# A change to a kernel

A Trainium2 kernel in raw Bass. Each change is traced through the code before it is run; then its result is given, and at the end why.

## The inputs

From the reference program:

~~~python
kernel_name = 'mk_decoder_preln_d1_seqx_r4_db1b48'
~~~

The reference program's inputs, by name, type and shape:

~~~text
x: float32 [4, 1024, 256]
ctx_1024: float32 [4, 77, 256]
L0_attn_Wq: float32 [256, 256]
L0_attn_Wk: float32 [256, 256]
L0_attn_Wv: float32 [256, 256]
L0_attn_Wo: float32 [256, 256]
L0_ffn_W_exp: float32 [256, 1024]
L0_ffn_b_exp: float32 [1024]
L0_ffn_up_weights: float32 [10, 512, 2, 2]
L0_ffn_up_bias: float32 [1024]
L0_ffn_down_weights: float32 [10, 512, 2, 2]
L0_ffn_W_con: float32 [1024, 256]
L0_ffn_b_con: float32 [256]
L0_ffn_down_bias: float32 [256]
~~~

## The kernel

This version passes the check below. Parts that the changes do not touch are left out, as marked.

~~~python
from contextlib import ExitStack
import concourse.bass as bass
from concourse import mybir
F32 = mybir.dt.float32
BF16 = mybir.dt.bfloat16
ALU = mybir.AluOpType
ACT = mybir.ActivationFunctionType
AX = mybir.AxisListType
P = 128
B, L, D = 4, 1024, 256
NH, HD = 16, 16
S = 77
HID = 1024
KD = D // P
TT = L // P
HALF = 512
HT = HID // P
NG = 4
GH = NH // NG
PARTS = 3
Q_PART = [0, 0, 0, 1, 1, 2]
K_PART = [0, 1, 2, 0, 1, 0]
STACK = len(Q_PART) * HD
LN_EPS, Z_EPS = 1e-5, 1e-5
W_BLK = 16
CB = L // W_BLK
T = S + W_BLK - 1
BIG = 1e30
N_STAGE = 10
DC = D + 1
def attention_steps():
    return [(g, qc, kt) for g in range(NG) for qc in range(L // HALF) for kt in range((qc + 1) * HALF // P)]
def norm_units(kind, b):
    return ([("stats", kind, b, i) for i in range(4)] + [("variance", kind, b), ("rstd", kind, b)]
            + [("normal", kind, b, i) for i in range(4)])
def make_plan():
    ns = len(attention_steps())
    pace = 38
    front = lambda b: norm_units("x", b) + [("turn_x", b, i) for i in range(4)] + [("qk", b, i) for i in range(8)]
    back = lambda b: norm_units("student", b) + [("turn_s", b, i) for i in range(4)] + [("dist", b, i) for i in range(2)]
    values = lambda b: [("value", b, i) for i in range(TT // 2)]
    plan = [("context", b) for b in range(B)] + [("w_exp", i) for i in range(4)]
    plan += front(0) + values(0) + [("scores", 0, 0)]
    for b in range(B):
        fill = (back(b - 1) if b else []) + (front(b + 1) if b + 1 < B else [])
        done = 0
        for n in range(ns):
            if n + 1 < ns:
                plan.append(("scores", b, n + 1))
            plan.append(("products", b, n))
            upto = min(len(fill), max(0, (n - 1) * pace // (ns - 4)))
            plan += fill[done:upto]
            done = max(done, upto)
        assert done == len(fill)
        if b + 1 < B:
            plan += values(b + 1) + [("scores", b + 1, 0)]
        plan += [("wo", b, i) for i in range(TT // 2)]
    plan += back(B - 1)
    plan += [("w1", i) for i in range(4)] + [("warp",)]
    def ready(b):
        return ([("along", b, i) for i in range(TT // 2)] + norm_units("ffn", b)
                + [("turn_f", b, i) for i in range(4)])
    plan += ready(0)
    for b in range(B):
        plan += [("hidden", b, 0, m) for m in range(HT)]
        more = ready(b + 1) if b + 1 < B else []
        for m in range(HT):
            plan.append(("hidden", b, 1, m))
            plan += more[m * len(more) // HT:(m + 1) * len(more) // HT]
        plan += [("out", b, i) for i in range(TT // 2)]
    return plan
ITEM_KINDS = ("context", "w_exp", "turn_x", "qk", "value", "wo", "turn_s", "dist", "w1", "along", "turn_f", "out")
def layer(nc, x, ctx_in, Wq, Wk, Wv, Wo, W_exp, b_exp, up_w, up_b, down_w, W_con, b_con, down_b, out):
    steps = attention_steps()
    NS = len(steps)
    diag = [n for n, (g, qc, kt) in enumerate(steps) if kt * P >= qc * HALF]
    last_of = [n for n, (g, qc, kt) in enumerate(steps) if (kt + 1) * P == (qc + 1) * HALF]
    NO = len(last_of)
    def span(n):
        g, qc, kt = steps[n]
        q0 = max(qc * HALF, kt * P)
        return q0, (qc + 1) * HALF - q0
    plan = make_plan()
    item_of = {u: k for k, u in enumerate(u for u in plan if u[0] in ITEM_KINDS)}
    norm_of = {u[1:3]: k for k, u in enumerate(u for u in plan if u[0] == "variance")}
    def made(*unit):
        return item_of[unit] + 1
    def bank(*unit):
        return item_of[unit] % 2
    qk_dram = nc.dram_tensor("qk_parts", (B, 2, PARTS, D, L), BF16, kind="Internal").ap()
    dist_dram = nc.dram_tensor("dist", (B, S, L), F32, kind="Internal").ap()
    path_dram = nc.dram_tensor("path", (B, S, L), F32, kind="Internal").ap()
    mix_dram = nc.dram_tensor("mix", (HID, DC), F32, kind="Internal").ap()
    with ExitStack() as ctx:
        def sb(name, shape, dt=F32):
            return ctx.enter_context(nc.sbuf_tensor(name, shape, dt))
        def sem(name):
            return ctx.enter_context(nc.semaphore(name))
        X = sb("X", [P, B, TT, D])
        CTX = sb("CTX", [S, B, D])
        CTXT = sb("CTXT", [P, B, KD, S])
        AA = sb("AA", [S, B])
        IDENT = sb("IDENT", [P, P])
        ONES = sb("ONES", [P, S])
        MASK = sb("MASK", [P, P])
        WQKV = sb("WQKV", [P, KD, 3 * D])
        WOP = sb("WOP", [P, 2, D])
        BIAS = sb("BIAS", [P, D])
        BIAS2 = sb("BIAS2", [P, D])
        UPB = sb("UPB", [P, HT])
        BEFF = sb("BEFF", [P, HT])
        BEXP = sb("BEXP", [P, 8])
        ZT = sb("ZT", [P, HALF // 32])
        MIXA = sb("MIXA", [P, 8, DC])
        MIXT = sb("MIXT", [P, 4, DC])
        W1R = sb("W1R", [P, 8, DC])
        W2E = sb("W2E", [P, HT, DC])
        COEF = sb("COEF", [P, 2 * N_STAGE, 4, 4])
        STATS = sb("STATS", [P, TT, 6])
        MV = sb("MV", [P, TT, 2])
        VE = sb("VE", [P, TT])
        SD = sb("SD", [P, TT])
        RS = sb("RS", [P, TT])
        CORNER = sb("CORNER", [P, 1])
        START = sb("START", [P, 1])
        MIN2 = sb("MIN2", [P, CB])
        MOVE = sb("MOVE", [P, CB + 1])
        ENTER = sb("ENTER", [P, CB])
        XN = sb("XN", [P, TT, D])
        XNT = sb("XNT", [P, KD, L])
        ARENA = sb("ARENA", [P, ARENA_WORDS])
        at = [0]
        def view(words, dt=F32):
            a = ARENA[:, at[0]:at[0] + words]
            at[0] += words
            assert at[0] <= ARENA_WORDS, at[0]
            return a if dt == F32 else a.bitcast(dt)
        QP = view(2 * 2 * PARTS * L // 2, BF16).rearrange("p (m s c t) -> p m s c t", m=2, s=2, c=PARTS)
        at[0] = 0
        SNT = view(KD * L).rearrange("p (k t) -> p k t", k=KD)
        SQT = view(KD * L).rearrange("p (k t) -> p k t", k=KD)
        DSQ = view(L)
        DN = view(L)
        QST = view(2 * GH * L // 2, BF16).rearrange("p (u j t) -> p u j t", u=2, j=GH)
        KST = view(2 * GH * L // 2, BF16).rearrange("p (u j t) -> p u j t", u=2, j=GH)
        V1 = view(TT * NH * 32).rearrange("p (t h e) -> p t h e", t=TT, h=NH)
        A = view(2 * GH * HALF).rearrange("p (u j q) -> p u j q", u=2, j=GH)
        ONT = view(2 * L).rearrange("p (g t) -> p g t", g=2)
        TR = view(HALF).rearrange("p (t e) -> p t e", e=32)
        TB = view(2 * HALF).rearrange("p (q t e) -> p q t e", q=2, e=32)
        R1 = view(HALF)
        WE = A
        at[0] = 0
        DSK = view(T * CB).rearrange("p (t c) -> p t c", t=T)
        at[0] = 0
        PATH = view((T + 1) * (CB + 1)).rearrange("p (t c) -> p t c", t=T + 1)
        RSK = view((T + 1) * (CB + 1)).rearrange("p (t c) -> p t c", t=T + 1)
        LEFT_BACK = view(T * (CB + 1)).rearrange("p (t c) -> p t c", t=T)
        LEFT = LEFT_BACK[:, ::-1, ::-1]
        CODE_BACK = view((T + 1) * (CB + 1)).rearrange("p (t c) -> p t c", t=T + 1)
        CODE = CODE_BACK[:, ::-1]
        M2 = DSK
        UPM = CODE[:, 0:T, 0:CB]
        at[0] = 0
        HGE = view(2 * HT * HALF).rearrange("p (u m t) -> p u m t", u=2, m=HT)
        OUTB = view(2 * 2 * D).rearrange("p (u t d) -> p u t d", u=2, t=2)
        XFT = [XNT, view(KD * L).rearrange("p (k t) -> p k t", k=KD)]
        XB = view(TT * D).rearrange("p (t d) -> p t d", t=TT)
        PT = view(B * L)[0:S].rearrange("p (b t) -> p b t", b=B)
        W1E = MIXA.rearrange("p r d -> p (r d)")[:, 0:KD * HID].rearrange("p (k h) -> p k h", k=KD)
        psS = ctx.enter_context(nc.psum_tensor("psS", [P, 2, 2, HALF], F32))
        psO = ctx.enter_context(nc.psum_tensor("psO", [P, 2, HALF], F32))
        psW = ctx.enter_context(nc.psum_tensor("psW", [P, 2, HALF], F32))
        s_const = sem("s_const")
# ... lines 175 to 180 left out
        s_ready = sem("s_ready")
# ... lines 182 to 198 left out
        s_dist_out = sem("s_dist_out")
        s_dsk0 = sem("s_dsk0")
        s_dsk_in = sem("s_dsk_in")
        s_pre = sem("s_pre")
        s_row = sem("s_row")
        s_move = sem("s_move")
        s_enter = sem("s_enter")
        s_mark = sem("s_mark")
        s_path_out = sem("s_path_out")
        s_pt_in = sem("s_pt_in")
# ... lines 209 to 213 left out
        LAYOUT = {"A": (P, 1), "C": (16, 8), "D": (2, 64), "B": (1, P)}
        UP = [("A", [0, 1, 2]), ("C", [3, 4, 5]), ("D", [6, 7, 8]), ("B", [9])]
        DOWN = [(name, list(reversed(stages))) for name, stages in reversed(UP)]
        LOWBIT = {"A": 0, "C": 3, "D": 6, "B": 7}
        def pieces(name, dram, n):
            hi, lo = LAYOUT[name]
            if lo == 1:
                return [(0, P, dram.rearrange("(p r) c -> p r c", r=n))]
            v = dram.rearrange("(h r l) c -> h l r c", h=hi, r=n)
            return [(h * lo, lo, v[h]) for h in range(hi)]
        block = ctx.enter_context(nc.Block())
        @block.sync
        def _(sp):
# ... lines 227 to 238 left out
            def parts_out(b, m):
                for i in range(2):
                    sp.wait_ge(s_split, b * 8 + 4 * m + 2 * i + 2)
                    dst = qk_dram[b, i].rearrange("c (m p) t -> m p c t", m=2)[m]
                    sp.dma_start(dst, QP[:, m, i]).then_inc(s_parts_out, 16)
                sp.wait_ge(s_parts_out, b * 64 + 32 * (m + 1))
            def stack_in(b, g):
                if b * NG + g >= 2:
                    sp.wait_ge(s_qk, (b * NG + g - 1) * 2 * NS // NG)
                for slot in range(len(Q_PART)):
                    rows = slice(slot * HD, (slot + 1) * HD)
                    for i, (dst, part) in enumerate(((QST, Q_PART), (KST, K_PART))):
                        src = qk_dram[b, i, part[slot]].rearrange("(g j d) t -> g d j t", g=NG, j=GH)[g]
                        sp.dma_start(dst[rows, g % 2], src).then_inc(s_stack[g % 2], 16)
            def dist_out(b):
                sp.wait_ge(s_dn, b * 2 + 2)
                sp.dma_start(dist_dram[b], DN[0:S]).then_inc(s_dist_out, 16)
# ... lines 256 to 259 left out
            for b in range(B):
                stack_in(b, 2)
                if b:
# ... lines 263 to 269 left out
            sp.wait_ge(s_dsk0, 1)
            sp.wait_ge(s_dist_out, 16 * B)
            dist_v = dist_dram.rearrange("b i (w c) -> w b i c", w=W_BLK)
            for w in range(W_BLK):
                sp.dma_start(DSK[w:w + 97:32, w:w + S], dist_v[w]).then_inc(s_dsk_in, 16)
            sp.wait_ge(s_mark, T + 1)
            path_v = path_dram.rearrange("b i (w c) -> w b i c", w=W_BLK)
            for w in range(W_BLK):
                sp.dma_start(path_v[w], PATH[w:w + 97:32, w:w + S, 0:CB]).then_inc(s_path_out, 16)
            sp.wait_ge(s_path_out, 16 * W_BLK)
            sp.dma_start(PT, path_dram.rearrange("b i t -> i b t")).then_inc(s_pt_in, 16)
# ... lines 281 to 287 left out
        def _(pool):
            n_const = [0]
            def const(ins):
                ins.then_inc(s_const, 1)
                n_const[0] += 1
# ... lines 293 to 296 left out
            const(pool.memset(CORNER[:], BIG))
# ... lines 298 to 312 left out
            def load(dst, src):
                pool.dma_start(dst, src).then_inc(s_mix_dma, 16)
                n_dma[0] += 16
            def loaded():
                pool.wait_ge(s_mix_dma, n_dma[0])
            def mixed():
                pool.wait_ge(s_mix, n_mix[0])
            def mix(ins):
                ins.then_inc(s_mix, 1)
                n_mix[0] += 1
            for u, (plan, w) in enumerate(((UP, up_w), (DOWN, down_w))):
                for name, stages in plan:
# ... lines 325 to 343 left out
                        def halves(t):
                            return t[:, :, 0:width].rearrange("p (a x c) d -> p x a c d", x=2, c=c_n)
# ... lines 346 to 373 left out
        @block.scalar
        def _(act):
            for u in plan:
                kind = u[0]
                if kind == "variance":
                    act.wait_ge(s_var, norm_of[u[1:]] + 1)
                    nc.scalar.activation(SD[:], VE[:], ACT.Sqrt).then_inc(s_sd, 1)
                elif kind == "qk":
                    _, b, i = u
                    m, s, h = i // 4, (i // 2) % 2, i % 2
                    if i == 0 and b >= 2:
                        act.wait_ge(s_dist_out, 16 * (b - 1))
                    act.wait_ge(s_ready, made(*u))
                    nc.scalar.activation(QP[:, m, s, 0, h * HALF:(h + 1) * HALF], psW[:, bank(*u)], ACT.Copy,
                                         scale=0.25 if s == 0 else 1.0).then_inc(s_part1, 1)
                elif kind == "scores":
                    _, b, n = u
                    q0, N = span(n)
                    G = b * NS + n
                    for a in range(2):
                        act.wait_ge(s_qk, 2 * G + a + 1)
                        if G >= 2 and a == 0:
                            act.wait_ge(s_av, G - 1)
                        nc.scalar.activation(A[:, G % 2, 2 * a:2 * a + 2, 0:N], psS[:, a, :, 0:N],
                                             ACT.Square).then_inc(s_sq, 1)
                elif kind == "turn_s":
                    _, b, i = u
                    h, k = i // 2, i % 2
                    act.wait_ge(s_free, made(*u))
                    nc.scalar.activation(SQT[:, k, h * HALF:(h + 1) * HALF], SNT[:, k, h * HALF:(h + 1) * HALF],
                                         ACT.Square).then_inc(s_sqt, 1)
                elif kind == "dist":
                    _, b, h = u
                    act.wait_ge(s_free, made(*u))
                    nc.scalar.activation(DN[0:S, h * HALF:(h + 1) * HALF], DSQ[0:S, h * HALF:(h + 1) * HALF],
                                         ACT.Sqrt).then_inc(s_dn, 1)
                elif kind == "hidden":
                    _, b, h, m = u
                    n = h * HT + m
                    if m == 0 and b:
                        act.wait_ge(s_ready, made("out", b - 1, 2 * h + 1))
                    act.wait_ge(s_hid, b * 2 * HT + n + 1)
                    nc.scalar.activation(HGE[:, h, m], psS[:, (n % 4) // 2, n % 2], ACT.Gelu,
                                         bias=BEFF[:, m:m + 1]).then_inc(s_gelu, 1)
        @block.vector
        def _(dve):
            n_vec = [0]
            def vec(ins):
                ins.then_inc(s_vec, 1)
                n_vec[0] += 1
            def settled():
                dve.wait_ge(s_vec, n_vec[0])
# ... lines 426 to 433 left out
            def mask(b, n):
                dve.wait_ge(s_sq, 2 * (b * NS + n) + 2)
                blk = A[:, (b * NS + n) % 2, :, 0:P]
                nc.vector.tensor_tensor(out=blk, in0=blk, in1=MASK[:].unsqueeze(1).to_broadcast([P, GH, P]),
                                        op=ALU.mult).then_inc(s_mask, 1)
            def heads_out(b, n):
                g, qc, kt = steps[n]
                o = b * NO + last_of.index(n)
                dve.wait_ge(s_av, b * NS + n + 1)
                nc.vector.transpose(TR.rearrange("p t e -> p (t e)"), psO[:, o % 2]).then_inc(s_o_read, 1)
                dve.wait_ge(s_o_read, o + 1)
                vec(nc.vector.tensor_scalar(ZT[:], TR[:, :, HD], Z_EPS, None, ALU.add))
                settled()
                vec(nc.vector.reciprocal(ZT[:], ZT[:]))
                settled()
                vec(nc.vector.tensor_tensor(out=TB[:, qc, :, HD * (g % 2):HD * (g % 2 + 1)], in0=TR[:, :, 0:HD],
                                            in1=ZT[:].unsqueeze(2).to_broadcast([P, HALF // 32, HD]), op=ALU.mult))
                settled()
                if g % 2:
                    nc.vector.transpose(ONT[:, g // 2, qc * HALF:(qc + 1) * HALF],
                                        TB[:, qc].rearrange("p t e -> p (t e)")).then_inc(s_ont, 1)
            def forward():
                for t in range(T):
                    dve.wait_ge(s_row, t + 1)
                    above, row = RSK[:, t], RSK[:, t + 1]
                    nc.vector.tensor_tensor(out=MIN2[:], in0=above[:, 1:CB + 1], in1=above[:, 0:CB], op=ALU.min).then_inc(s_pre, 1)
                    nc.vector.stream_shuffle(row[:, 0:1], above[:, CB:CB + 1], FROM_LEFT).then_inc(s_pre, 1)
                    dve.wait_ge(s_pre, 2 * t + 2)
                    nc.vector.tensor_tensor_scan(row[:, 1:CB + 1], MIN2[:], DSK[:, t], row[:, 0:1],
                                                 ALU.min, ALU.add).then_inc(s_row, 1)
                dve.wait_ge(s_row, T + 1)
            def moves():
                up, dg = RSK[:, 0:T, 1:CB + 1], RSK[:, 0:T, 0:CB]
                vec(nc.vector.tensor_tensor(out=M2, in0=up, in1=dg, op=ALU.min))
                vec(nc.vector.tensor_tensor(out=UPM, in0=up, in1=dg, op=ALU.is_lt))
                vec(nc.vector.memset(CODE[:, T], 1.0))
                vec(nc.vector.memset(CODE[:, 0:T, CB], 0.0))
                vec(nc.vector.memset(LEFT[:, :, CB], 0.0))
                settled()
                vec(nc.vector.tensor_scalar(UPM, UPM, -2.0, 1.0, ALU.mult, ALU.add))
                vec(nc.vector.tensor_tensor(out=LEFT[:, :, 0:CB], in0=M2, in1=RSK[:, 1:T + 1, 0:CB], op=ALU.is_gt))
                settled()
                vec(nc.vector.scalar_tensor_tensor(out=CODE[:, 0:T, 0:CB], in0=LEFT[:, :, 0:CB], scalar=0.0, in1=UPM,
                                                   op0=ALU.is_equal, op1=ALU.mult))
                vec(nc.vector.memset(PATH[:, T], 0.0))
                settled()
                nc.vector.tensor_copy(PATH[:, T, CB:CB + 1], START[:]).then_inc(s_mark, 1)
                vec(nc.vector.stream_shuffle(LEFT[:, 0:T - 1, CB], LEFT[:, 1:T, 0], FROM_RIGHT))
                vec(nc.vector.stream_shuffle(CODE[:, 0:T - 1, CB], CODE[:, 1:T, 0], FROM_RIGHT))
                settled()
            def backward():
                for s in range(T):
                    t = T - 1 - s
                    below, row = PATH[:, t + 1], PATH[:, t]
                    dve.wait_ge(s_mark, s + 1)
                    nc.vector.tensor_tensor(out=MOVE[:], in0=below, in1=CODE[:, t + 1], op=ALU.mult).then_inc(s_move, 1)
                    nc.vector.stream_shuffle(row[:, CB:CB + 1], below[:, 0:1], FROM_RIGHT).then_inc(s_enter, 1)
                    dve.wait_ge(s_move, s + 1)
                    nc.vector.scalar_tensor_tensor(out=ENTER[:], in0=MOVE[:, 0:CB], scalar=-1.0, in1=MOVE[:, 1:CB + 1],
                                                   op0=ALU.is_equal, op1=ALU.max).then_inc(s_enter, 1)
                    dve.wait_ge(s_enter, 2 * s + 2)
                    nc.vector.tensor_tensor_scan(row[:, 0:CB][:, ::-1], LEFT_BACK[:, s, 0:CB], ENTER[:, ::-1],
                                                 row[:, CB:CB + 1], ALU.mult, ALU.add).then_inc(s_mark, 1)
            for u in plan:
# ... lines 498 to 529 left out
                elif kind == "normal":
                    _, what, b, i = u
                    for t in (2 * i, 2 * i + 1):
                        ins = nc.vector.tensor_scalar(XN[:, t], X[:, b, t], MV[:, t, 0:1], RS[:, t:t + 1],
                                                      ALU.subtract, ALU.mult)
                    ins.then_inc(s_xn, 1)
                elif kind in ("turn_x", "turn_s", "turn_f"):
# ... lines 537 to 540 left out
                    dst = {"turn_x": XNT, "turn_s": SNT, "turn_f": XFT[b % 2]}[kind]
# ... lines 542 to 574 left out
                elif kind == "dist":
                    _, b, h = u
                    nc.vector.tensor_scalar(DSQ[0:S, h * HALF:(h + 1) * HALF], got[0:S], AA[:, b:b + 1], 0.0,
                                            ALU.add, ALU.max).then_inc(s_free, 1)
                    if u == ("dist", B - 1, 1):
                        dve.wait_ge(s_dist_out, 16 * B)
                        nc.vector.memset(DSK, 0.0).then_inc(s_dsk0, 1)
                        vec(nc.vector.memset(RSK[:, 0], BIG))
                        settled()
                        nc.vector.tensor_copy(RSK[:, 0, 0:1], CORNER[:]).then_inc(s_row, 1)
# ... lines 585 to 587 left out
                elif kind == "warp":
                    vec(nc.vector.tensor_tensor(out=BEFF[:], in0=UPB[:], in1=W1R[:, :, D], op=ALU.add))
                    dve.wait_ge(s_dsk_in, 16 * W_BLK)
                    forward()
                    moves()
                    backward()
# ... lines 594 to 606 left out
        def _(pe):
# ... lines 608 to 611 left out
            def scores(b, n):
                g, qc, kt = steps[n]
                q0, N = span(n)
                G = b * NS + n
# ... lines 616 to 624 left out
            def products(b, n):
                g, qc, kt = steps[n]
                q0, N = span(n)
                G = b * NS + n
# ... lines 629 to 641 left out
            for u in plan:
                kind = u[0]
                if kind in ITEM_KINDS:
                    if item_of[u] >= 2:
                        pe.wait_ge(s_free, item_of[u] - 1)
                    W = psW[:, bank(*u)]
# ... lines 648 to 657 left out
                elif kind in ("turn_x", "turn_s", "turn_f"):
# ... lines 659 to 662 left out
                    for t in range(4):
                        ins = nc.tensor.transpose(W[:, t * P:(t + 1) * P], XN[:, 4 * h + t, k * P:(k + 1) * P], IDENT[:])
# ... lines 665 to 693 left out
                elif kind == "dist":
# ... lines 695 to 697 left out
                    for k in range(KD):
# ... lines 699 to 709 left out
                elif kind == "along":
                    _, b, i = u
                    if b == 0 and i == 0:
                        pe.wait_ge(s_pt_in, 16)
                    for j in range(2):
                        t = 2 * i + j
                        ins = nc.tensor.matmul(W[:, j * D:(j + 1) * D], PT[:, b, t * P:(t + 1) * P], CTX[:, b],
# ... lines 717 to 739 left out
N_CONST = 5 + 2 + 2 * B
ARENA_WORDS = 27300
N_MIX = 1 + 2 * N_STAGE * 6
N_MIX_DMA = 16 * (2 * (3 * 1 + 3 * 16 + 3 * 2 + 1) + 1 + 2 * ((1 + 16) + (16 + 2) + (2 + 1)) + 1 + 2)
FROM_LEFT = [W_BLK] + list(range(W_BLK - 1)) + list(range(W_BLK, 32))
FROM_RIGHT = list(range(1, 32)) + [31]
_INS = ['x', 'ctx_1024', 'L0_attn_Wq', 'L0_attn_Wk', 'L0_attn_Wv', 'L0_attn_Wo', 'L0_ffn_W_exp', 'L0_ffn_b_exp',
        'L0_ffn_up_weights', 'L0_ffn_up_bias', 'L0_ffn_down_weights', 'L0_ffn_W_con', 'L0_ffn_b_con', 'L0_ffn_down_bias']
def kernel(**inputs):
# ... lines 749 to 753 left out
    for name in _INS:
        a = np.ascontiguousarray(inputs[name])
        arrays[f"in_{name}"] = a
        args.append(nc.dram_tensor(f"in_{name}", a.shape, mybir.dt.from_np(a.dtype), kind="ExternalInput").ap())
    args.append(nc.dram_tensor("out_0", (B, L, D), F32, kind="ExternalOutput").ap())
# ... lines 759 to 762 left out
~~~

## The check

Each version is built for the chip and then run in the instruction-level simulator with its race detector on. The run must end, and the outputs must be finite and agree with the reference within bounds. A version can fail by a data race, a semaphore race, a deadlock, NaN or inf, wrong values, a read of memory that it has not written, or a refusal by the build. The simulator fills memory that was never written with NaN and refuses most reads of bytes that still belong to an earlier tile.

## Change 1, to the kernel above

~~~diff
--- before.py
+++ after.py
@@ -28,47 +28,51 @@
 BIG = 1e30
 N_STAGE = 10
 DC = D + 1
+PASS = [slice(0, 96), slice(96, 128)]
+CH, GRP, RING = 23, 4, 8
+CP = CB + 2
 def attention_steps():
     return [(g, qc, kt) for g in range(NG) for qc in range(L // HALF) for kt in range((qc + 1) * HALF // P)]
 def norm_units(kind, b):
     return ([("stats", kind, b, i) for i in range(4)] + [("variance", kind, b), ("rstd", kind, b)]
             + [("normal", kind, b, i) for i in range(4)])
+def spread(parts, fill):
+    plan = []
+    for n, units in enumerate(parts):
+        plan += units + fill[n * len(fill) // len(parts):(n + 1) * len(fill) // len(parts)]
+    return plan
 def make_plan():
     ns = len(attention_steps())
-    pace = 38
     front = lambda b: norm_units("x", b) + [("turn_x", b, i) for i in range(4)] + [("qk", b, i) for i in range(8)]
     back = lambda b: norm_units("student", b) + [("turn_s", b, i) for i in range(4)] + [("dist", b, i) for i in range(2)]
     values = lambda b: [("value", b, i) for i in range(TT // 2)]
+    warp = lambda p: ([("warp_start", p)] + [("forward", p, t) for t in range(T)] + [("moves", p)]
+                      + [("backward", p, t) for t in reversed(range(T))])
+    ready = lambda b: ([("along", b, i) for i in range(TT // 2)] + norm_units("ffn", b)
+                       + [("turn_f", b, i) for i in range(4)])
     plan = [("context", b) for b in range(B)] + [("w_exp", i) for i in range(4)]
     plan += front(0) + values(0) + [("scores", 0, 0)]
     for b in range(B):
-        fill = (back(b - 1) if b else []) + (front(b + 1) if b + 1 < B else [])
-        done = 0
-        for n in range(ns):
-            if n + 1 < ns:
-                plan.append(("scores", b, n + 1))
-            plan.append(("products", b, n))
-            upto = min(len(fill), max(0, (n - 1) * pace // (ns - 4)))
-            plan += fill[done:upto]
-            done = max(done, upto)
-        assert done == len(fill)
+        steps = [([("scores", b, n + 1)] if n + 1 < ns else []) + [("products", b, n)] for n in range(ns)]
         if b + 1 < B:
-            plan += values(b + 1) + [("scores", b + 1, 0)]
-        plan += [("wo", b, i) for i in range(TT // 2)]
-    plan += back(B - 1)
-    plan += [("w1", i) for i in range(4)] + [("warp",)]
-    def ready(b):
-        return ([("along", b, i) for i in range(TT // 2)] + norm_units("ffn", b)
-                + [("turn_f", b, i) for i in range(4)])
+            plan += steps[0] + spread(steps[1:-3], (back(b - 1) if b else []) + front(b + 1))
+            plan += sum(steps[-3:], []) + values(b + 1) + [("scores", b + 1, 0)] + [("wo", b, i) for i in range(TT // 2)]
+        else:
+            plan += steps[0] + spread(steps[1:9], back(b - 1))
+            rest = steps[9:] + [[("wo", b, i)] for i in range(TT // 2)] + [[u] for u in back(b)]
+            rest.insert(4, [("w1", i) for i in range(4)] + [("bias",)])
+            plan += spread(rest, warp(0))
     plan += ready(0)
+    parts = []
     for b in range(B):
-        plan += [("hidden", b, 0, m) for m in range(HT)]
+        parts += [[("hidden", b, 0, m)] for m in range(HT)]
         more = ready(b + 1) if b + 1 < B else []
         for m in range(HT):
-            plan.append(("hidden", b, 1, m))
-            plan += more[m * len(more) // HT:(m + 1) * len(more) // HT]
-        plan += [("out", b, i) for i in range(TT // 2)]
-    return plan
+            parts.append([("hidden", b, 1, m)] + more[m * len(more) // HT:(m + 1) * len(more) // HT])
+            if (b, m) == (B - 2, 0):
+                warped = len(parts) - 1
+        parts += [[("out", b, i)] for i in range(TT // 2)]
+    return plan + spread(parts[:warped], warp(1)) + sum(parts[warped:], [])
 ITEM_KINDS = ("context", "w_exp", "turn_x", "qk", "value", "wo", "turn_s", "dist", "w1", "along", "turn_f", "out")
 def layer(nc, x, ctx_in, Wq, Wk, Wv, Wo, W_exp, b_exp, up_w, up_b, down_w, W_con, b_con, down_b, out):
     steps = attention_steps()
@@ -88,8 +92,12 @@
     def bank(*unit):
         return item_of[unit] % 2
     qk_dram = nc.dram_tensor("qk_parts", (B, 2, PARTS, D, L), BF16, kind="Internal").ap()
-    dist_dram = nc.dram_tensor("dist", (B, S, L), F32, kind="Internal").ap()
-    path_dram = nc.dram_tensor("path", (B, S, L), F32, kind="Internal").ap()
+    dist_dram = nc.dram_tensor("dist", (B, W_BLK * (T + 1) * CB), F32, kind="Internal").ap()
+    path_dram = nc.dram_tensor("path", (B, W_BLK * (T + 1) * CB), BF16, kind="Internal").ap()
+    def by_step(dram, b):
+        return dram[b, 0:W_BLK * T * CB].rearrange("(w t c) -> w t c", w=W_BLK, t=T)
+    def by_row(dram, b):
+        return dram[b].rearrange("(w t c) -> t w c", w=W_BLK, t=T + 1)[0:S]
     mix_dram = nc.dram_tensor("mix", (HID, DC), F32, kind="Internal").ap()
     with ExitStack() as ctx:
         def sb(name, shape, dt=F32):
@@ -123,11 +131,12 @@
         RS = sb("RS", [P, TT])
         CORNER = sb("CORNER", [P, 1])
         START = sb("START", [P, 1])
-        MIN2 = sb("MIN2", [P, CB])
-        MOVE = sb("MOVE", [P, CB + 1])
-        ENTER = sb("ENTER", [P, CB])
-        XN = sb("XN", [P, TT, D])
-        XNT = sb("XNT", [P, KD, L])
+        MOVE = sb("MOVE", [P, CB + 1], BF16)
+        ENTER = sb("ENTER", [P, CB], BF16)
+        FIRST = sb("FIRST", [P, CB + 1], BF16)
+        XX = sb("XX", [P, TT * D + KD * L])
+        XN = XX[:, 0:TT * D].rearrange("p (t d) -> p t d", t=TT)
+        XNT = XX[:, TT * D:TT * D + KD * L].rearrange("p (k t) -> p k t", k=KD)
         ARENA = sb("ARENA", [P, ARENA_WORDS])
         at = [0]
         def view(words, dt=F32):
@@ -135,12 +144,22 @@
             at[0] += words
             assert at[0] <= ARENA_WORDS, at[0]
             return a if dt == F32 else a.bitcast(dt)
+        def view_back():
+            return (view(KD * L).rearrange("p (k t) -> p k t", k=KD), view(KD * L).rearrange("p (k t) -> p k t", k=KD),
+                    view(L), view(L))
         QP = view(2 * 2 * PARTS * L // 2, BF16).rearrange("p (m s c t) -> p m s c t", m=2, s=2, c=PARTS)
         at[0] = 0
-        SNT = view(KD * L).rearrange("p (k t) -> p k t", k=KD)
-        SQT = view(KD * L).rearrange("p (k t) -> p k t", k=KD)
-        DSQ = view(L)
-        DN = view(L)
+        BACK = [view_back()] * (B - 1)
+        R1 = ARENA[:, at[0]:at[0] + HALF]
+        ROWS = view((RING + 1) * (CB + 1)).rearrange("p (t c) -> p t c", t=RING + 1)
+        MINS = view(RING * CB).rearrange("p (t c) -> p t c", t=RING)
+        UPM = view(GRP * CB // 2, BF16).rearrange("p (t c) -> p t c", t=GRP)
+        warp_end = at[0]
+        at[0] = 0
+        DSK = view(2 * CH * CB).rearrange("p (u t c) -> p u t c", u=2, t=CH)
+        CODE = view((T + 1) * CP // 2, BF16).rearrange("p (t c) -> p t c", t=T + 1)
+        LEFT0 = XX[:, 0:T * CP // 2].bitcast(BF16).rearrange("p (t c) -> p t c", t=T)
+        at[0] = warp_end
         QST = view(2 * GH * L // 2, BF16).rearrange("p (u j t) -> p u j t", u=2, j=GH)
         KST = view(2 * GH * L // 2, BF16).rearrange("p (u j t) -> p u j t", u=2, j=GH)
         V1 = view(TT * NH * 32).rearrange("p (t h e) -> p t h e", t=TT, h=NH)
@@ -148,25 +167,18 @@
         ONT = view(2 * L).rearrange("p (g t) -> p g t", g=2)
         TR = view(HALF).rearrange("p (t e) -> p t e", e=32)
         TB = view(2 * HALF).rearrange("p (q t e) -> p q t e", q=2, e=32)
-        R1 = view(HALF)
+        ZERO = TB.rearrange("p q t e -> p (q t e)")[:, 0:W_BLK * (T + 1) * CB // P]
         WE = A
-        at[0] = 0
-        DSK = view(T * CB).rearrange("p (t c) -> p t c", t=T)
-        at[0] = 0
-        PATH = view((T + 1) * (CB + 1)).rearrange("p (t c) -> p t c", t=T + 1)
-        RSK = view((T + 1) * (CB + 1)).rearrange("p (t c) -> p t c", t=T + 1)
-        LEFT_BACK = view(T * (CB + 1)).rearrange("p (t c) -> p t c", t=T)
-        LEFT = LEFT_BACK[:, ::-1, ::-1]
-        CODE_BACK = view((T + 1) * (CB + 1)).rearrange("p (t c) -> p t c", t=T + 1)
-        CODE = CODE_BACK[:, ::-1]
-        M2 = DSK
-        UPM = CODE[:, 0:T, 0:CB]
-        at[0] = 0
+        at[0] = warp_end
+        BACK = BACK + [view_back()]
+        XN_LAST = view(TT * D).rearrange("p (t d) -> p t d", t=TT)
+        at[0] = warp_end
+        LEFT = [LEFT0, view(T * CP // 2, BF16).rearrange("p (t c) -> p t c", t=T)]
         HGE = view(2 * HT * HALF).rearrange("p (u m t) -> p u m t", u=2, m=HT)
         OUTB = view(2 * 2 * D).rearrange("p (u t d) -> p u t d", u=2, t=2)
         XFT = [XNT, view(KD * L).rearrange("p (k t) -> p k t", k=KD)]
         XB = view(TT * D).rearrange("p (t d) -> p t d", t=TT)
-        PT = view(B * L)[0:S].rearrange("p (b t) -> p b t", b=B)
+        PT = view(3 * L)[0:S].rearrange("p (b t) -> p b t", b=3)
         W1E = MIXA.rearrange("p r d -> p (r d)")[:, 0:KD * HID].rearrange("p (k h) -> p k h", k=KD)
         psS = ctx.enter_context(nc.psum_tensor("psS", [P, 2, 2, HALF], F32))
         psO = ctx.enter_context(nc.psum_tensor("psO", [P, 2, HALF], F32))
@@ -197,7 +209,11 @@
         s_sqt = sem("s_sqt")
         s_dn = sem("s_dn")
         s_dist_out = sem("s_dist_out")
+        s_zero = sem("s_zero")
         s_dsk0 = sem("s_dsk0")
+        s_ring = sem("s_ring")
+        s_kind = sem("s_kind")
+        s_moves = sem("s_moves")
         s_dsk_in = sem("s_dsk_in")
         s_pre = sem("s_pre")
         s_row = sem("s_row")
@@ -252,7 +268,12 @@
                         sp.dma_start(dst[rows, g % 2], src).then_inc(s_stack[g % 2], 16)
             def dist_out(b):
                 sp.wait_ge(s_dn, b * 2 + 2)
-                sp.dma_start(dist_dram[b], DN[0:S]).then_inc(s_dist_out, 16)
+                if b == 0:
+                    sp.wait_ge(s_zero, 16 * B)
+                sp.dma_start(by_row(dist_dram, b), BACK[b][3][0:S].rearrange("p (w c) -> p w c", w=W_BLK)).then_inc(s_dist_out, 16)
+            sp.wait_ge(s_const, N_CONST)
+            for b in range(B):
+                sp.dma_start(dist_dram[b].rearrange("(p n) -> p n", p=P), ZERO).then_inc(s_zero, 16)
             parts_out(0, 0)
             stack_in(0, 0)
             stack_in(0, 1)
@@ -267,17 +288,6 @@
                         parts_out(b + 1, m)
                         stack_in(b + 1, m)
             dist_out(B - 1)
-            sp.wait_ge(s_dsk0, 1)
-            sp.wait_ge(s_dist_out, 16 * B)
-            dist_v = dist_dram.rearrange("b i (w c) -> w b i c", w=W_BLK)
-            for w in range(W_BLK):
-                sp.dma_start(DSK[w:w + 97:32, w:w + S], dist_v[w]).then_inc(s_dsk_in, 16)
-            sp.wait_ge(s_mark, T + 1)
-            path_v = path_dram.rearrange("b i (w c) -> w b i c", w=W_BLK)
-            for w in range(W_BLK):
-                sp.dma_start(path_v[w], PATH[w:w + 97:32, w:w + S, 0:CB]).then_inc(s_path_out, 16)
-            sp.wait_ge(s_path_out, 16 * W_BLK)
-            sp.dma_start(PT, path_dram.rearrange("b i t -> i b t")).then_inc(s_pt_in, 16)
             for b in range(B):
                 for i in range(TT // 2):
                     sp.wait_ge(s_free, made("out", b, i))
@@ -294,6 +304,7 @@
             const(pool.memset(MASK[:], 1.0))
             const(pool.memset(ONES[:], 1.0))
             const(pool.memset(START[:], 0.0))
+            const(pool.memset(ZERO, 0.0))
             const(pool.memset(CORNER[:], BIG))
             pool.wait_ge(s_const, n_const[0])
             const(pool.affine_select(out=IDENT[:], in_=IDENT[:], compare_op=ALU.not_equal, fill=1.0, base=0,
@@ -371,6 +382,50 @@
                 load(W2E[p0:p0 + n, :, 0:D], v)
             loaded()
             assert (n_mix[0], n_dma[0]) == (N_MIX, N_MIX_DMA), (n_mix, n_dma)
+            def distances(p, k):
+                for b in SEQS[p]:
+                    pool.dma_start(DSK[32 * b:32 * b + W_BLK, k % 2],
+                                   by_step(dist_dram, b)[:, k * CH:(k + 1) * CH]).then_inc(s_dsk_in, 16)
+            for u in plan:
+                if u[0] == "warp_start":
+                    p = u[1]
+                    pool.wait_ge(s_dist_out, 16 * (SEQS[p][-1] + 1))
+                    if p == 0:
+                        pool.memset(DSK, 0.0).then_inc(s_dsk0, 1)
+                        pool.wait_ge(s_dsk0, 1)
+                    for k in range(2):
+                        distances(p, k)
+                elif u[0] == "forward":
+                    _, p, t = u
+                    if t % GRP < GRP - 1:
+                        continue
+                    q, g = PASS[p], t // GRP
+                    r = t % RING - GRP + 1
+                    pool.wait_ge(s_row, p * (T + 1) + t + 2)
+                    if g and r == 0:
+                        pool.tensor_copy(ROWS[q, 0], ROWS[q, RING]).then_inc(s_ring, 1)
+                        pool.wait_ge(s_ring, p * N_WRAP + g * GRP // RING)
+                    up, dg = ROWS[q, r:r + GRP, 1:CB + 1], ROWS[q, r:r + GRP, 0:CB]
+                    lf = LEFT[p][q, t - GRP + 1:t + 1, 0:CB]
+                    pool.tensor_tensor(out=UPM[q], in0=up, in1=dg, op=ALU.is_lt).then_inc(s_kind, 1)
+                    pool.tensor_tensor(out=lf, in0=MINS[q, r:r + GRP], in1=ROWS[q, r + 1:r + GRP + 1, 1:CB + 1],
+                                       op=ALU.is_gt).then_inc(s_kind, 1)
+                    pool.wait_ge(s_kind, 2 * (p * (T // GRP) + g + 1))
+                    pool.scalar_tensor_tensor(out=CODE[q, t - GRP + 1:t + 1, 0:CB], in0=UPM[q], scalar=-2.0, in1=lf,
+                                              op0=ALU.mult, op1=ALU.subtract).then_inc(s_moves, 1)
+                    k = (t + 1) // CH + 1
+                    if (t + 1) // CH > (t + 1 - GRP) // CH and 2 <= k < T // CH:
+                        distances(p, k)
+                elif u[0] == "backward" and u[2] == 0:
+                    p = u[1]
+                    pool.wait_ge(s_mark, (p + 1) * (T + 1))
+                    for b in SEQS[p]:
+                        pool.dma_start(by_step(path_dram, b), CODE[32 * b:32 * b + W_BLK, 1:T + 1, 0:CB]).then_inc(s_path_out, 16)
+                    pool.wait_ge(s_path_out, 16 * (SEQS[p][-1] + 1))
+                    for b in SEQS[p]:
+                        if b >= 3:
+                            pool.wait_ge(s_ready, made("along", b - 3, TT // 2 - 1))
+                        pool.dma_start(PT[:, b % 3].rearrange("p (w c) -> p w c", w=W_BLK), by_row(path_dram, b)).then_inc(s_pt_in, 16)
         @block.scalar
         def _(act):
             for u in plan:
@@ -400,16 +455,20 @@
                     _, b, i = u
                     h, k = i // 2, i % 2
                     act.wait_ge(s_free, made(*u))
+                    SNT, SQT = BACK[b][0:2]
                     nc.scalar.activation(SQT[:, k, h * HALF:(h + 1) * HALF], SNT[:, k, h * HALF:(h + 1) * HALF],
                                          ACT.Square).then_inc(s_sqt, 1)
                 elif kind == "dist":
                     _, b, h = u
                     act.wait_ge(s_free, made(*u))
+                    DSQ, DN = BACK[b][2:4]
                     nc.scalar.activation(DN[0:S, h * HALF:(h + 1) * HALF], DSQ[0:S, h * HALF:(h + 1) * HALF],
                                          ACT.Sqrt).then_inc(s_dn, 1)
                 elif kind == "hidden":
                     _, b, h, m = u
                     n = h * HT + m
+                    if m == 0 and b == 0:
+                        act.wait_ge(s_dist_out, 16 * B)
                     if m == 0 and b:
                         act.wait_ge(s_ready, made("out", b - 1, 2 * h + 1))
                     act.wait_ge(s_hid, b * 2 * HT + n + 1)
@@ -439,6 +498,8 @@
             def heads_out(b, n):
                 g, qc, kt = steps[n]
                 o = b * NO + last_of.index(n)
+                if (b, n) == (0, last_of[0]):
+                    dve.wait_ge(s_zero, 16 * B)
                 dve.wait_ge(s_av, b * NS + n + 1)
                 nc.vector.transpose(TR.rearrange("p t e -> p (t e)"), psO[:, o % 2]).then_inc(s_o_read, 1)
                 dve.wait_ge(s_o_read, o + 1)
@@ -452,48 +513,50 @@
                 if g % 2:
                     nc.vector.transpose(ONT[:, g // 2, qc * HALF:(qc + 1) * HALF],
                                         TB[:, qc].rearrange("p t e -> p (t e)")).then_inc(s_ont, 1)
-            def forward():
-                for t in range(T):
-                    dve.wait_ge(s_row, t + 1)
-                    above, row = RSK[:, t], RSK[:, t + 1]
-                    nc.vector.tensor_tensor(out=MIN2[:], in0=above[:, 1:CB + 1], in1=above[:, 0:CB], op=ALU.min).then_inc(s_pre, 1)
-                    nc.vector.stream_shuffle(row[:, 0:1], above[:, CB:CB + 1], FROM_LEFT).then_inc(s_pre, 1)
-                    dve.wait_ge(s_pre, 2 * t + 2)
-                    nc.vector.tensor_tensor_scan(row[:, 1:CB + 1], MIN2[:], DSK[:, t], row[:, 0:1],
-                                                 ALU.min, ALU.add).then_inc(s_row, 1)
-                dve.wait_ge(s_row, T + 1)
-            def moves():
-                up, dg = RSK[:, 0:T, 1:CB + 1], RSK[:, 0:T, 0:CB]
-                vec(nc.vector.tensor_tensor(out=M2, in0=up, in1=dg, op=ALU.min))
-                vec(nc.vector.tensor_tensor(out=UPM, in0=up, in1=dg, op=ALU.is_lt))
-                vec(nc.vector.memset(CODE[:, T], 1.0))
-                vec(nc.vector.memset(CODE[:, 0:T, CB], 0.0))
-                vec(nc.vector.memset(LEFT[:, :, CB], 0.0))
+            def warp_start(p):
+                q = PASS[p]
+                vec(nc.vector.memset(ROWS[q, 0], BIG))
+                vec(nc.vector.memset(FIRST[q], 0.0))
                 settled()
-                vec(nc.vector.tensor_scalar(UPM, UPM, -2.0, 1.0, ALU.mult, ALU.add))
-                vec(nc.vector.tensor_tensor(out=LEFT[:, :, 0:CB], in0=M2, in1=RSK[:, 1:T + 1, 0:CB], op=ALU.is_gt))
+                vec(nc.vector.tensor_copy(FIRST[q, CB:CB + 1], START[q]))
+                nc.vector.tensor_copy(ROWS[q, 0, 0:1], CORNER[q]).then_inc(s_row, 1)
+            def forward(p, t):
+                q, n = PASS[p], p * T + t
+                above = ROWS[q, (t - 1) % RING + 1 if t else 0]
+                row, least = ROWS[q, t % RING + 1], MINS[q, t % RING]
+                if t % CH == 0:
+                    dve.wait_ge(s_dsk_in, 16 * sum(len(SEQS[i]) * (t // CH + 1 if i == p else T // CH) for i in range(p + 1)))
+                if t % GRP == 0 and t >= RING:
+                    dve.wait_ge(s_moves, p * (T // GRP) + (t - RING) // GRP + 1)
+                dve.wait_ge(s_row, p * (T + 1) + t + 1)
+                nc.vector.tensor_tensor(out=least, in0=above[:, 1:CB + 1], in1=above[:, 0:CB], op=ALU.min).then_inc(s_pre, 1)
+                nc.vector.stream_shuffle(row[:, 0:1], above[:, CB:CB + 1], FROM_LEFT).then_inc(s_pre, 1)
+                dve.wait_ge(s_pre, 2 * n + 2)
+                nc.vector.tensor_tensor_scan(row[:, 1:CB + 1], least, DSK[q, t // CH % 2, t % CH], row[:, 0:1],
+                                             ALU.min, ALU.add).then_inc(s_row, 1)
+            def moves(p):
+                q = PASS[p]
+                dve.wait_ge(s_moves, (p + 1) * (T // GRP))
+                vec(nc.vector.memset(CODE[q, T], 0.0))
+                vec(nc.vector.memset(CODE[q, T - 1, CB:CB + 1], 0.0))
+                vec(nc.vector.memset(LEFT[p][q, T - 1, CB:CB + 1], 0.0))
+                vec(nc.vector.stream_shuffle(LEFT[p][q, 0:T - 1, CB], LEFT[p][q, 1:T, 0], FROM_RIGHT))
+                vec(nc.vector.stream_shuffle(CODE[q, 0:T - 1, CB], CODE[q, 1:T, 0], FROM_RIGHT))
                 settled()
-                vec(nc.vector.scalar_tensor_tensor(out=CODE[:, 0:T, 0:CB], in0=LEFT[:, :, 0:CB], scalar=0.0, in1=UPM,
-                                                   op0=ALU.is_equal, op1=ALU.mult))
-                vec(nc.vector.memset(PATH[:, T], 0.0))
-                settled()
-                nc.vector.tensor_copy(PATH[:, T, CB:CB + 1], START[:]).then_inc(s_mark, 1)
-                vec(nc.vector.stream_shuffle(LEFT[:, 0:T - 1, CB], LEFT[:, 1:T, 0], FROM_RIGHT))
-                vec(nc.vector.stream_shuffle(CODE[:, 0:T - 1, CB], CODE[:, 1:T, 0], FROM_RIGHT))
-                settled()
-            def backward():
-                for s in range(T):
-                    t = T - 1 - s
-                    below, row = PATH[:, t + 1], PATH[:, t]
-                    dve.wait_ge(s_mark, s + 1)
-                    nc.vector.tensor_tensor(out=MOVE[:], in0=below, in1=CODE[:, t + 1], op=ALU.mult).then_inc(s_move, 1)
-                    nc.vector.stream_shuffle(row[:, CB:CB + 1], below[:, 0:1], FROM_RIGHT).then_inc(s_enter, 1)
-                    dve.wait_ge(s_move, s + 1)
-                    nc.vector.scalar_tensor_tensor(out=ENTER[:], in0=MOVE[:, 0:CB], scalar=-1.0, in1=MOVE[:, 1:CB + 1],
-                                                   op0=ALU.is_equal, op1=ALU.max).then_inc(s_enter, 1)
-                    dve.wait_ge(s_enter, 2 * s + 2)
-                    nc.vector.tensor_tensor_scan(row[:, 0:CB][:, ::-1], LEFT_BACK[:, s, 0:CB], ENTER[:, ::-1],
-                                                 row[:, CB:CB + 1], ALU.mult, ALU.add).then_inc(s_mark, 1)
+                nc.vector.tensor_copy(ENTER[q, 0:1], START[q]).then_inc(s_mark, 1)
+            def backward(p, t):
+                q, n = PASS[p], p * T + T - 1 - t
+                below, row = CODE[q, t + 2] if t + 1 < T else FIRST[q], CODE[q, t + 1]
+                dve.wait_ge(s_mark, n + p + 1)
+                nc.vector.scalar_tensor_tensor(out=MOVE[q], in0=row[:, 0:CB + 1], scalar=1.0, in1=below[:, 0:CB + 1],
+                                               op0=ALU.add, op1=ALU.mult).then_inc(s_move, 1)
+                dve.wait_ge(s_move, n + 1)
+                nc.vector.scalar_tensor_tensor(out=ENTER[q], in0=MOVE[q, 0:CB], scalar=-1.0, in1=MOVE[q, 1:CB + 1],
+                                               op0=ALU.is_equal, op1=ALU.max).then_inc(s_enter, 1)
+                nc.vector.stream_shuffle(row[:, CB:CB + 1], below[:, 0:1], FROM_RIGHT).then_inc(s_enter, 1)
+                dve.wait_ge(s_enter, 2 * n + 2)
+                nc.vector.tensor_tensor_scan(row[:, 0:CB][:, ::-1], LEFT[p][q, t, 1:CB + 1][:, ::-1], ENTER[q, ::-1],
+                                             row[:, CB:CB + 1], ALU.mult, ALU.add).then_inc(s_mark, 1)
             for u in plan:
                 kind = u[0]
                 if kind in ITEM_KINDS and kind != "qk":
@@ -530,7 +593,8 @@
                 elif kind == "normal":
                     _, what, b, i = u
                     for t in (2 * i, 2 * i + 1):
-                        ins = nc.vector.tensor_scalar(XN[:, t], X[:, b, t], MV[:, t, 0:1], RS[:, t:t + 1],
+                        dst = XN_LAST if (what, b) == ("student", B - 1) else XN
+                        ins = nc.vector.tensor_scalar(dst[:, t], X[:, b, t], MV[:, t, 0:1], RS[:, t:t + 1],
                                                       ALU.subtract, ALU.mult)
                     ins.then_inc(s_xn, 1)
                 elif kind in ("turn_x", "turn_s", "turn_f"):
@@ -538,7 +602,7 @@
                     h, k = i // 2, i % 2
                     if kind == "turn_s" and i == 0 and b + 1 < B:
                         dve.wait_ge(s_parts_out, 64 * (b + 2))
-                    dst = {"turn_x": XNT, "turn_s": SNT, "turn_f": XFT[b % 2]}[kind]
+                    dst = {"turn_x": XNT, "turn_s": BACK[b][0], "turn_f": XFT[b % 2]}[kind]
                     nc.vector.tensor_copy(dst[:, k, h * HALF:(h + 1) * HALF], got).then_inc(s_free, 1)
                 elif kind == "qk":
                     _, b, i = u
@@ -574,23 +638,22 @@
                                             op=ALU.add).then_inc(s_free, 1)
                 elif kind == "dist":
                     _, b, h = u
+                    DSQ = BACK[b][2]
                     nc.vector.tensor_scalar(DSQ[0:S, h * HALF:(h + 1) * HALF], got[0:S], AA[:, b:b + 1], 0.0,
                                             ALU.add, ALU.max).then_inc(s_free, 1)
-                    if u == ("dist", B - 1, 1):
-                        dve.wait_ge(s_dist_out, 16 * B)
-                        nc.vector.memset(DSK, 0.0).then_inc(s_dsk0, 1)
-                        vec(nc.vector.memset(RSK[:, 0], BIG))
-                        settled()
-                        nc.vector.tensor_copy(RSK[:, 0, 0:1], CORNER[:]).then_inc(s_row, 1)
                 elif kind == "w1":
                     h, k = u[1] // 2, u[1] % 2
                     nc.vector.tensor_copy(W1E[:, k, h * HALF:(h + 1) * HALF], got).then_inc(s_free, 1)
-                elif kind == "warp":
+                elif kind == "bias":
                     vec(nc.vector.tensor_tensor(out=BEFF[:], in0=UPB[:], in1=W1R[:, :, D], op=ALU.add))
-                    dve.wait_ge(s_dsk_in, 16 * W_BLK)
-                    forward()
-                    moves()
-                    backward()
+                elif kind == "warp_start":
+                    warp_start(u[1])
+                elif kind == "forward":
+                    forward(*u[1:])
+                elif kind == "moves":
+                    moves(u[1])
+                elif kind == "backward":
+                    backward(*u[1:])
                 elif kind == "out":
                     _, b, i = u
                     if i == 0:
@@ -660,8 +723,9 @@
                     h, k = i // 2, i % 2
                     what = {"turn_x": "x", "turn_s": "student", "turn_f": "ffn"}[kind]
                     pe.wait_ge(s_xn, 4 * norm_of[what, b] + 2 * h + 2)
+                    src = XN_LAST if (what, b) == ("student", B - 1) else XN
                     for t in range(4):
-                        ins = nc.tensor.transpose(W[:, t * P:(t + 1) * P], XN[:, 4 * h + t, k * P:(k + 1) * P], IDENT[:])
+                        ins = nc.tensor.transpose(W[:, t * P:(t + 1) * P], src[:, 4 * h + t, k * P:(k + 1) * P], IDENT[:])
                 elif kind == "qk":
                     _, b, i = u
                     m, s, h = i // 4, (i // 2) % 2, i % 2
@@ -695,6 +759,7 @@
                     _, b, h = u
                     cols = slice(h * HALF, (h + 1) * HALF)
                     pe.wait_ge(s_free, made("turn_s", b, 2 * h + 1))
+                    SNT, SQT = BACK[b][0:2]
                     for k in range(KD):
                         nc.tensor.matmul(W[0:S], CTXT[:, b, k], SNT[:, k, cols], start=k == 0, stop=False)
                     pe.wait_ge(s_sqt, b * 4 + 2 * h + 2)
@@ -709,11 +774,11 @@
                         ins = nc.tensor.transpose(W[:, r * P:(r + 1) * P], W1R[:, 4 * h + r, k * P:(k + 1) * P], IDENT[:])
                 elif kind == "along":
                     _, b, i = u
-                    if b == 0 and i == 0:
-                        pe.wait_ge(s_pt_in, 16)
+                    if i == 0:
+                        pe.wait_ge(s_pt_in, 16 * SEQS_UNTIL[b])
                     for j in range(2):
                         t = 2 * i + j
-                        ins = nc.tensor.matmul(W[:, j * D:(j + 1) * D], PT[:, b, t * P:(t + 1) * P], CTX[:, b],
+                        ins = nc.tensor.matmul(W[:, j * D:(j + 1) * D], PT[:, b % 3, t * P:(t + 1) * P], CTX[:, b],
                                                start=True, stop=True)
                 elif kind == "hidden":
                     _, b, h, m = u
@@ -737,8 +802,11 @@
                                                    start=m == 0, stop=m == HT - 1)
                 if kind in ITEM_KINDS:
                     ins.then_inc(s_ready, 1)
-N_CONST = 5 + 2 + 2 * B
-ARENA_WORDS = 27300
+N_CONST = 6 + 2 + 2 * B
+ARENA_WORDS = 27430
+SEQS = [[0, 1, 2], [3]]
+SEQS_UNTIL = [3, 3, 3, 4]
+N_WRAP = (T // GRP - 1) * GRP // RING
 N_MIX = 1 + 2 * N_STAGE * 6
 N_MIX_DMA = 16 * (2 * (3 * 1 + 3 * 16 + 3 * 2 + 1) + 1 + 2 * ((1 + 16) + (16 + 2) + (2 + 1)) + 1 + 2)
 FROM_LEFT = [W_BLK] + list(range(W_BLK - 1)) + list(range(W_BLK, 32))
~~~

### Trace

1. Hunks in order.
- Constants: PASS, CH=23, GRP=4, RING=8, CP=66.
- Plan: the warp is cut into units, `warp(0)` spread over batch 3 and `warp(1)` over the hidden phase.
- DRAM: `dist` and `path` become skewed buffers, `path` in BF16.
- SBUF: BF16 MOVE/ENTER/FIRST; XN and XNT move into XX; arena views BACK, ROWS, MINS, UPM, DSK, CODE, LEFT, XN_LAST, PT.
- Semaphores: s_zero, s_ring, s_kind, s_moves are new.
- SP: zeroing DMAs are added, warp DMAs removed.
- Pool: ZERO memset, `distances`, the move codes, path and PT DMAs.
- ACT: BACK views and one s_dist_out wait.
- DVE: TB guard, ring-based forward, in-place backward, XN_LAST.
- PE: XN_LAST, BACK, PT[b % 3] and the s_pt_in counts. Module constants follow.

2. Does the arena fit? BACK is 2048+2048+1024+1024 = 6144 words. ROWS 9*65=585 ends at 6729, MINS 512 at 7241, UPM 128 at 7369. QST, KST, V1 and A of 4096 each end at 23753, then ONT 25801, TR 26313, TB 27337. DSK 2944 plus CODE 3069 = 6013, below 6144. Later, LEFT[1] ends at 10405, HGE 18597, OUTB 19621, XFT[1] 21669, XB 23717, PT 26789. All are under 27430.

3. Does the skew address correctly? by_row puts (w,i) at (93w+i)*64; by_step reads (92w+t)*64, so t=i+w, at most 91. For t<w the location is row 93-w+t of block w-1, at least 78, which only the zeroing wrote. `sp.wait_ge(s_zero, 16 * B)` orders zeroing before dist_out(0), the first of the dist writes. ZERO is 16*93*64/128=744 words of TB, and DVE waits s_zero before its first heads_out. This closes.

4. Do the reused regions hold?
- LEFT0 takes 3036 of XX's 4096 words. Values(3), the last XNT reads before LEFT0 takes its bytes, are consumed by DVE before batch 3; student 2's XN is consumed before warp_start(0); student 3 uses XN_LAST.
- DSK and CODE lie over BACK[0..2]. Pool waits s_dist_out 48 before `pool.memset(DSK, 0.0)`.
- LEFT[1] lies over BACK[3]. Pool waits s_dist_out 64 for pass 1, and ACT waits 64 before HGE.
- R1 aliases ROWS; the lines that use R1 are left out.

5. Can Pool, SP and DVE wait on each other at warp_start(0)? stack_in(3,2) needs s_qk 13*24=312, scores step 11 of batch 3. `rest` starts with step 9 and 186 warp units are spread over 60 parts, so DVE meets forward(0,0) after step 9. Scores(3,11) is ahead of products(3,10), and needs squares of step 10, which need s_av of step 8 only. The following SP lines are left out; the printed part gives no cycle.

6. What does DVE wait for before the first forward? Pool executes `for k in range(2): distances(p, k)` with no wait between. In pass 0 that is six DMAs, three for chunk 0 and three for chunk 1, each `.then_inc(s_dsk_in, 16)`. DVE at t=0 waits 16*3*(0+1)=48, out of 96 increments in flight. May the 48 be met without chunk 0 complete? The Trainium skill (DMA: Bandwidth & Descriptors) says the 16 SDMA engines finish independently, that each posts a +1, and that when two DMAs in flight share a semaphore the later one's early completions can fill the count. It also says that a common queue gives no completion order across engines. Engines 0–7 may post all six of theirs: 8*6=48, with nothing from engines 8–15. Then the wait passes with chunk 0 not fully landed. No other wait stands between these DMAs and the scan over `DSK[q, 0, 0]`. Pass 1 repeats it: four chunks of three sequences in pass 0 give 192, the wait is 208, and both b=3 DMAs are in flight towards 224.

7. Later chunks: Pool issues k=2 at t=23 after s_row 25, and DVE already passed its 96 wait at t=23. k=3 comes at t=47, after the 144 wait at t=46. At t=71, k=4 is refused by `k < T // CH`. Only the first wait of each pass is ambiguous.

8. Is the ring guarded? DVE at t=8 waits s_moves 1, which covers group 0. Steps 8..11 write slots 1..4. Pool group 1 (t=7, r=4) reads `up, dg = ROWS[q, 4:8, ...]`, slots 4..7, after s_row 9. Step 11 writes slot 11%8+1=4 and no wait between t=8 and t=11 covers group 1. The read and the write of slot 4 are unordered.

9. Second boundary: Pool group 2 (t=11, r=0) copies ROWS[8] to ROWS[0] after s_row 13. DVE step 15 writes slot 8; the group's wait at t=12 is s_moves (12-8)//4+1=2, groups 0 and 1 only. DVE never waits s_ring. This is a second unordered pair. MINS is safe: steps 8..11 write 0..3, group 1 reads 4..7.

10. Ring counts: g=2 waits s_ring 1, g=22 waits 11, N_WRAP=22*4//8=11. s_kind: two per group, 2*(23p+g+1). s_moves reaches 23 per pass. These agree.

11. Move codes: CODE=-2*up-left; adding 1 gives 1 diagonal, -1 up, 0 left, and -2 when both compare true. ENTER takes max(MOVE==-1, next), so -2 acts as no entry. Small integers are exact in BF16. Backward overwrites row t+1 after s_move and s_enter; FIRST supplies the row below T. Its counts n+p+1 and 2n+2 match the increments.

12. PT: path is BF16 and PT F32; the cast is issued from GpSimd, as the skill requires. PT slot 0 is reused for b=3 after along(0,3). PE waits 48, and the fourth DMA cannot be issued before that wait. This closes.

13. Ranking: the s_dsk_in wait at forward(0,0) is ambiguous on every schedule and is met at the first warp step. The ring's missing order is also structural, but comes at step 11. The forecast is a semaphore race first, with the ROWS data race as the main alternative.

Verdict before the run: it fails with a semaphore race (chance of passing: 6 in 100).

### Result

The version deadlocked.

~~~text
DeadlockException: Deadlock detected!
simulate(): machine quiescent with 29 timeline(s) still parked — deadlock:
  Core 0: DVE is stuck at I-3124 (EventSemaphore, just before kernel.py:532): s_dsk_in (Sem132) is 0 and must be >= 48. Nothing found on this core adds to it.
  Core 0: SP is stuck at I-314 (DMACopy, kernel.py:268): s_qk (Sem118) is 314 and must be >= 336. PE I-8191 (Matmult, kernel.py:685) would add 1, but comes 5 instructions after I-8185, where PE is stuck; 69 more instructions would add to it.
  Core 0: PL is stuck at I-9341 (EventSemaphore, just
~~~

## Trying a fix

DVE waits in `forward(0, 0)` for `s_dsk_in` 48 and reads 0, so Pool issued no `distances` DMA. SP's 336 is `stack_in(3, 3)`, a consequence; the PL line is cut. Pool's function binds `plan` in `for u, (plan, w) in enumerate(...)`; after it `plan` is DOWN, whose entries begin "A" to "D". The added `for u in plan` therefore matches no warp unit. Pool needs the unit list; calling `make_plan()` there leaves unseen mixing lines alone. The revived branch also needs step 6's chunk order and the ring order of steps 8 and 9: wait for all earlier groups before each group's last row. Its left test must read the left neighbour, columns `0:CB`, as the old `moves` did, whereas `1:CB + 1` is the cell itself.

~~~diff
--- before.py
+++ after.py
@@ -387,5 +387,5 @@
                     pool.dma_start(DSK[32 * b:32 * b + W_BLK, k % 2],
                                    by_step(dist_dram, b)[:, k * CH:(k + 1) * CH]).then_inc(s_dsk_in, 16)
-            for u in plan:
+            for u in make_plan():
                 if u[0] == "warp_start":
                     p = u[1]
@@ -396,4 +396,5 @@
                     for k in range(2):
                         distances(p, k)
+                        pool.wait_ge(s_dsk_in, 16 * (len(SEQS[0]) * (T // CH) * p + len(SEQS[p]) * (k + 1)))
                 elif u[0] == "forward":
                     _, p, t = u
@@ -409,5 +410,5 @@
                     lf = LEFT[p][q, t - GRP + 1:t + 1, 0:CB]
                     pool.tensor_tensor(out=UPM[q], in0=up, in1=dg, op=ALU.is_lt).then_inc(s_kind, 1)
-                    pool.tensor_tensor(out=lf, in0=MINS[q, r:r + GRP], in1=ROWS[q, r + 1:r + GRP + 1, 1:CB + 1],
+                    pool.tensor_tensor(out=lf, in0=MINS[q, r:r + GRP], in1=ROWS[q, r + 1:r + GRP + 1, 0:CB],
                                        op=ALU.is_gt).then_inc(s_kind, 1)
                     pool.wait_ge(s_kind, 2 * (p * (T // GRP) + g + 1))
@@ -527,6 +528,6 @@
                 if t % CH == 0:
                     dve.wait_ge(s_dsk_in, 16 * sum(len(SEQS[i]) * (t // CH + 1 if i == p else T // CH) for i in range(p + 1)))
-                if t % GRP == 0 and t >= RING:
-                    dve.wait_ge(s_moves, p * (T // GRP) + (t - RING) // GRP + 1)
+                if t % GRP == GRP - 1 and t >= GRP:
+                    dve.wait_ge(s_moves, p * (T // GRP) + t // GRP)
                 dve.wait_ge(s_row, p * (T + 1) + t + 1)
                 nc.vector.tensor_tensor(out=least, in0=above[:, 1:CB + 1], in1=above[:, 0:CB], op=ALU.min).then_inc(s_pre, 1)
~~~

Pool now runs the warp units; `s_dist_out` 48 should be reachable, since SP is already at the later `stack_in(3, 3)`. Chunk 1 starts only after 48, or 208 in pass 1. Steps 11 and 15 wait for 2 and 3 groups, so slots 4 and 8 are free, and the group waited for never needs the waiting row. The risk is that these Pool instructions and the casting DMA were never built or run before, so a refusal or another hidden race remains possible. Chance of passing: 66 in 100.

The patched version was refused by the build.

~~~text
AssertionError: tensor_tensor on nc.gpsimd: is_lt with in0 dt.float32, in1 dt.float32 and out dt.bfloat16 has no Pool-engine datapath: with a floating-point out the Pool engine runs only pow, or add, subtract and mult on floating-point inputs (neuron-cc: NCC_IBIR766 "the Pool engine only supports pow/add/subtract/mult for float TensorTensor", or NCC_IXCG966 / NCC_IXCG083 when in0 is a 32- or 64-bit integer); use nc.vector.tensor_tensor
  line 828, in kernel: layer(nc, *args)
  line 297, in layer: @block.gpsimd
  line 411, in _: pool.tensor_tensor(out=UPM[q], in0=up, in1=dg, op=ALU.is_lt).then_inc(s_kind, 1)
~~~

### A second try, on top of the first

The first try's cause holds: the revived loop is now traced, and a fault that the shadowed `plan` hid shows. The build refuses `is_lt` for `UPM` on `nc.gpsimd`: a `tensor_tensor` with a floating-point output there allows only pow, or add, subtract and mult. The change moved this work to Pool; the following `is_gt` into `lf` has the same form. The message asks for `nc.vector`, where the old `moves` made both comparisons. A repair can have the codes made on DVE. Moving the whole group, ring copy included, into DVE's `forward` keeps the ring and its counts and leaves no further Pool arithmetic open to refusal. Waits on `s_row`, `s_ring` and `s_kind` order each dependent read; the `s_moves` wait now guards reuse of `UPM`. Pool keeps the memset and DMAs, with chunk refills behind `s_row`.

~~~diff
--- before.py
+++ after.py
@@ -401,18 +401,5 @@
                     if t % GRP < GRP - 1:
                         continue
-                    q, g = PASS[p], t // GRP
-                    r = t % RING - GRP + 1
                     pool.wait_ge(s_row, p * (T + 1) + t + 2)
-                    if g and r == 0:
-                        pool.tensor_copy(ROWS[q, 0], ROWS[q, RING]).then_inc(s_ring, 1)
-                        pool.wait_ge(s_ring, p * N_WRAP + g * GRP // RING)
-                    up, dg = ROWS[q, r:r + GRP, 1:CB + 1], ROWS[q, r:r + GRP, 0:CB]
-                    lf = LEFT[p][q, t - GRP + 1:t + 1, 0:CB]
-                    pool.tensor_tensor(out=UPM[q], in0=up, in1=dg, op=ALU.is_lt).then_inc(s_kind, 1)
-                    pool.tensor_tensor(out=lf, in0=MINS[q, r:r + GRP], in1=ROWS[q, r + 1:r + GRP + 1, 0:CB],
-                                       op=ALU.is_gt).then_inc(s_kind, 1)
-                    pool.wait_ge(s_kind, 2 * (p * (T // GRP) + g + 1))
-                    pool.scalar_tensor_tensor(out=CODE[q, t - GRP + 1:t + 1, 0:CB], in0=UPM[q], scalar=-2.0, in1=lf,
-                                              op0=ALU.mult, op1=ALU.subtract).then_inc(s_moves, 1)
                     k = (t + 1) // CH + 1
                     if (t + 1) // CH > (t + 1 - GRP) // CH and 2 <= k < T // CH:
@@ -536,4 +523,18 @@
                 nc.vector.tensor_tensor_scan(row[:, 1:CB + 1], least, DSK[q, t // CH % 2, t % CH], row[:, 0:1],
                                              ALU.min, ALU.add).then_inc(s_row, 1)
+                if t % GRP == GRP - 1:
+                    g, r = t // GRP, t % RING - GRP + 1
+                    dve.wait_ge(s_row, p * (T + 1) + t + 2)
+                    if g and r == 0:
+                        nc.vector.tensor_copy(ROWS[q, 0], ROWS[q, RING]).then_inc(s_ring, 1)
+                        dve.wait_ge(s_ring, p * N_WRAP + g * GRP // RING)
+                    up, dg = ROWS[q, r:r + GRP, 1:CB + 1], ROWS[q, r:r + GRP, 0:CB]
+                    lf = LEFT[p][q, t - GRP + 1:t + 1, 0:CB]
+                    nc.vector.tensor_tensor(out=UPM[q], in0=up, in1=dg, op=ALU.is_lt).then_inc(s_kind, 1)
+                    nc.vector.tensor_tensor(out=lf, in0=MINS[q, r:r + GRP], in1=ROWS[q, r + 1:r + GRP + 1, 0:CB],
+                                            op=ALU.is_gt).then_inc(s_kind, 1)
+                    dve.wait_ge(s_kind, 2 * (p * (T // GRP) + g + 1))
+                    nc.vector.scalar_tensor_tensor(out=CODE[q, t - GRP + 1:t + 1, 0:CB], in0=UPM[q], scalar=-2.0, in1=lf,
+                                                   op0=ALU.mult, op1=ALU.subtract).then_inc(s_moves, 1)
             def moves(p):
                 q = PASS[p]
~~~

Comparisons run on DVE, as in the passing version, and each dependent read has its wait. Counts stay at 11 ring copies, 46 `s_kind` and 23 `s_moves` per pass. DVE writes CODE and LEFT only after `s_dsk_in`, hence after `s_dist_out` released the overlaid bytes. No new cycle appears: Pool needs only rows already made. The remaining risk is the never-run DMA path, the BF16 in-place trace, or an alias in lines left out. Chance of passing: 74 in 100.

The patched version passed the check.

The run confirms that Pool now emits its share and that the whole patched version passes; it was not run on a chip. The waits and the `0:CB` operand were not tested alone. The patch cures the fault. It gives up making the move codes on Pool beside DVE, and chunk 1's loads no longer overlap chunk 0's. The `(plan, w)` loop still shadows the name for any later walk. Try 1's "should be reachable" guesses where left-out lines put `dist_out(2)`.

## Why change 1 failed

The deciding rule is Python scoping, read from the code: a name bound anywhere in a function, and not declared `nonlocal` or `global` there, is local throughout it, so the outer plan was out of reach in the Pool builder. The passing kernel was protected because its Pool code as printed walks no plan after the mixing loop. A chip would hang too: the program holds a wait that no instruction satisfies.

The second rule comes from the build's message: a Pool `tensor_tensor` with a floating-point output cannot compare. The old `moves` was protected by running its comparisons on DVE.

The trace in hindsight. Step 6 went wrong at "Pool executes `for k in range(2): distances(p, k)`". It assumed that `plan` meant the layer's plan. Steps 4, 5, 7, 8, 9, 10, 11 and 12 also took Pool's warp work as emitted. Step 13 called the wait at forward(0,0) ambiguous on every schedule; as built it could never be met, so the semaphore race forecast there could not occur.

The count sharing in step 6 is a real hazard by the DMA page, though no run showed it. The patched version lets chunk 0's increments arrive before it issues chunk 1.

The overlaps of steps 8 and 9 are sound arithmetic had Pool run; no run showed them either. In the patched version DVE itself makes the codes of a group, and it waits on `s_ring` after a ring copy and on `s_kind` after the comparisons before it goes on to the rows that reuse the slots.

Step 11 checked the code's arithmetic but not whether Pool can compare, which the build refused. It also passed over a wrong operand: the LEFT comparison read `ROWS[q, r + 1:r + GRP + 1, 1:CB + 1]`, where the old code read `RSK[:, 1:T + 1, 0:CB]`. The patched version reads `0:CB`. Wrong values would likely have followed; that was not run.

To carry over. When a change adds a loop over an outer name inside a builder function, check whether that function rebinds the name anywhere, and confirm that the loop emits the increments that other engines wait for. Code that such a loop skips has not been checked by the build either.
